# A change to a kernel

A Trainium2 kernel in raw Bass. Each change is traced through the code before it is run; then its result is given, and at the end why.

## The inputs

From the reference program:

~~~python
kernel_name = 'mk_xattn_ffn_d1_seqx_r2_e5b600'
~~~

The reference program's inputs, by name, type and shape:

~~~text
x: float32 [16, 224, 512]
ctx_768: float32 [16, 750, 384]
mask_BxS2_bk0: bool [16, 750]
L0_xattn_W_q: float32 [512, 512]
L0_xattn_W_k: float32 [384, 512]
L0_xattn_W_v: float32 [384, 512]
L0_xattn_W_o: float32 [512, 512]
L0_xattn_b_o: float32 [512]
L0_ffn_Wr: float32 [512, 8]
L0_ffn_W1: float32 [8, 512, 2048]
L0_ffn_W2: float32 [8, 2048, 512]
~~~

## The kernel

This version passes the check below. Parts that the changes do not touch are left out, as marked.

~~~python
from contextlib import ExitStack
import concourse.bass as bass
from concourse import mybir
F32 = mybir.dt.float32
F32R = mybir.dt.float32r
I32 = mybir.dt.int32
U32 = mybir.dt.uint32
U8 = mybir.dt.uint8
ALU = mybir.AluOpType
ACT = mybir.ActivationFunctionType
AX = mybir.AxisListType
B, S, D = 16, 224, 512
SK, DC = 750, 384
H, DH = 8, 64
E, F = 8, 2048
NTOK = B * S
CAP = 1120
R = 112
NT = NTOK // R
KC = 125
NKEY = 2 * KC
DCH, CCH = D // 128, DC // 128
HP = H // 2
# ... lines 24 to 26 left out
NPAIR = B // 2
TP = 4
# ... lines 29 to 34 left out
def f32(ap):
    return ap.bitcast(F32)
# ... lines 37 to 39 left out
def held(engine, passed, sem, value):
    engine.wait_ge(sem, value)
    engine.sem_inc(passed, 1)
def preamble(nc, T, A):
    with ExitStack() as ctx:
# ... lines 45 to 47 left out
        sem = lambda n: ctx.enter_context(nc.semaphore(n))
# ... lines 49 to 52 left out
        def _(sp):
            sp.dma_start(mrow[:], A["mask"]).then_inc(mask_in, 16)
            load_front(sp, T, A, 0)
            sp.dma_start(T["bias"][:], A["bo"].rearrange("(a n) -> a n", a=1).partition_broadcast(R)).then_inc(b_in, 16)
# ... lines 57 to 59 left out
        def _(pool):
            pool.memset(T["ident"][:], 0.0).then_inc(cleared, 1)
# ... lines 62 to 68 left out
        def _(dve):
# ... lines 70 to 82 left out
        def _(pe):
# ... lines 84 to 86 left out
def load_front(sp, T, A, p):
    x = A["x"].rearrange("(q t r) d -> q r t d", t=TP, r=R)[bass.ds(p, 1)]
    sp.dma_start(T["x_sb"][:], x.rearrange("o r t d -> (o r) t d")).then_inc(T["x_in"], 16)
    for b in range(2):
        c = A["ctx"].rearrange("(q b) (c r) d -> q b r c d", b=2, r=KC)[bass.ds(p, 1)]
        sp.dma_start(T["c_sb"][:, 2 * b:2 * b + 2, :],
                     c[:, b, :, SK // KC - 2:SK // KC, :].rearrange("o r c d -> (o r) c d")).then_inc(T["c_in"], 16)
def clear_dump_rows(sp, T, A):
# ... lines 95 to 139 stand in the diff
    return out
def attention_short(nc, T, A):
    with ExitStack() as ctx:
        def sb(name, shape, dt=F32):
            return ctx.enter_context(nc.sbuf_tensor(name, shape, dt))
        def psum(name):
            return ctx.enter_context(nc.psum_tensor(name, [128, 512], F32))
        def sem(name):
            return ctx.enter_context(nc.semaphore(name))
        x_sb, c_sb, x_in, c_in = T["x_sb"], T["c_sb"], T["x_in"], T["c_in"]
        m_sb, mb = sb("m_sb", [R, 2, NKEY], U8), sb("mask_bias", [R, 2, NKEY])
        xr = sb("x_res", [R, TP, D])
        xn2 = sb("xn2", [R, TP, D])
# ... lines 153 to 157 left out
        P = sb("probs", [R, 4, 2, NKEY])
        pT = [sb(f"pT_{k}", [KC, 2, 2 * S], F32R) for k in ("hi", "lo")]
        oT = [sb(f"oT_{k}", [128, HP, TP * R], F32R) for k in ("hi", "lo")]
# ... lines 161 to 163 left out
        ring_slots = [w_raw[:, 0, :], w_raw[:, 1, :]] + [idle[:, i * D:(i + 1) * D] for i in range(DCH * TP * R // D)]
        NS = len(ring_slots)
        lgT = sb("lgT", [E, TP * R])
        nmax, ssum, rsum = sb("nmax", [R, 4, 2]), sb("ssum", [R, 4, 2]), sb("rsum", [R, 4, 2])
        st1, mv1, rs1 = sb("st1", [R, TP, 6]), sb("mv1", [R, TP, 2]), sb("rs1", [R, TP])
        st2, mv2, rs2 = sb("st2", [R, TP, 6]), sb("mv2", [R, TP, 2]), sb("rs2", [R, TP])
        psS, psT = [psum("psS0"), psum("psS1")], [psum("psT0"), psum("psT1")]
        psO, psJ = [psum("psO0"), psum("psO1")], [psum("psJ0"), psum("psJ1")]
        m_in, xr_in = sem("m_in"), sem("xr_in")
        x2_out, xn2_out = sem("x2_out"), sem("xn2_out")
        proj_mm, proj_hi, proj_done = sem("proj_mm"), sem("proj_hi"), sem("proj_done")
        s_mm, masked, exped, recip, normed = sem("s_mm"), sem("masked"), sem("exped"), sem("recip"), sem("normed")
        t_mm, pt_hi, pt_lo = sem("t_mm"), sem("pt_hi"), sem("pt_lo")
        o_mm, o_hi, o_lo = sem("o_mm"), sem("o_hi"), sem("o_lo")
        st1_done, var1, eps1, rs1_done, xn_done = sem("st1_done"), sem("var1"), sem("eps1"), sem("rs1_done"), sem("xn_done")
        st2_done, var2, eps2, rs2_done, xn2_done = sem("st2_done"), sem("var2"), sem("eps2"), sem("rs2_done"), sem("xn2_done")
        biased, lg_copied, lg_t, mbias, zeros = sem("biased"), sem("lg_copied"), sem("lg_t"), sem("mbias"), sem("zeros")
        passed = sem("passed")
        w_in, w_hi, w_lo = [sem(f"w_in{i}") for i in range(NS)], sem("w_hi_done"), sem("w_lo_done")
        rows = lambda ap, p, t=TP: ap.rearrange("(q t r) d -> q r t d", t=t, r=R)[bass.ds(p, 1)].rearrange("o r t d -> (o r) t d")
# ... lines 184 to 234 stand in the diff
                pool.wait_ge(var_sem, n)
                nc.gpsimd.tensor_tensor(rs, mv, T["eps"][0:R, 0:cols], ALU.add).then_inc(e_sem, 1)
                pool.wait_ge(e_sem, n)
# ... lines 238 to 270 stand in the diff
                    nc.scalar.activation(cT[0][:, i, :], src[:, 0:TP * KC], ACT.Copy).then_inc(proj_hi, 1)
                elif kind == "v":
                    nc.scalar.activation(v_sb[0][:, i, :, 0:64], v_half(src, 0), ACT.Copy)
                    nc.scalar.activation(v_sb[0][:, i, :, 128:192], v_half(src, 1), ACT.Copy).then_inc(proj_hi, 1)
                elif kind == "q":
                    nc.scalar.activation(qz[0][0][0:64, i % 2, :], src[0:64, 0:TP * R], ACT.Copy)
# ... lines 277 to 286 stand in the diff
                            e = nc.scalar.activation(P[:, i % 4, it, :], P[:, i % 4, it, :], ACT.Exp,
                                                     bias=nmax[:, i % 4, it:it + 1], scale=-1.0,
                                                     accum_out=ssum[:, i % 4, it:it + 1])
                        e.then_inc(exped, 1)
                    elif kind == "t":
# ... lines 292 to 321 stand in the diff
                    a, h, o = src[:, 0:TP * KC], cT[0][:, i, :], cT[1][:, i, :]
                elif kind == "v":
                    nc.vector.tensor_tensor(v_sb[1][:, i, :, 0:64], v_half(src, 0), f32(v_sb[0][:, i, :, 0:64]), ALU.subtract)
                    a, h, o = v_half(src, 1), v_sb[0][:, i, :, 128:192], v_sb[1][:, i, :, 128:192]
                elif kind == "q":
                    nc.vector.tensor_tensor(qz[0][1][0:64, i % 2, :], src[0:64, 0:TP * R], f32(qz[0][0][0:64, i % 2, :]), ALU.subtract)
                    a, h, o = src[64:128, 0:TP * R], qz[1][0][64:128, i % 2, :], qz[1][1][64:128, i % 2, :]
                else:
                    a, h, o = src[:, 0:TP * KC], kT[0][:, i % 2, :], kT[1][:, i % 2, :]
                nc.vector.tensor_tensor(o, a, f32(h), ALU.subtract).then_inc(proj_done, 1)
            def front_stats(n, t):
                if t == 0:
                    dve.wait_ge(x_in, 16 * n)
                s = nc.vector.bn_stats(st1[:, t, :], x_sb[:, t, :])
                if t == TP - 1:
                    s.then_inc(st1_done, 1)
            def front_aggr(n):
                held(dve, passed, st1_done, n)
                for t in range(TP):
                    s = nc.vector.bn_aggr(mv1[:, t, :], st1[:, t, :])
                s.then_inc(var1, 1)
            def front_apply(n, t):
                if t == 0:
                    dve.wait_ge(rs1_done, n)
                s = nc.vector.tensor_scalar(x_sb[:, t, :], x_sb[:, t, :], mv1[:, t, 0:1], rs1[:, t:t + 1],
                                            ALU.subtract, ALU.mult)
                if t == TP - 1:
                    s.then_inc(xn_done, 1)
            def mask_bias(n):
# ... lines 351 to 377 stand in the diff
                        for it in range(2):
                            s = nc.vector.tensor_tensor_reduce(
# ... lines 380 to 418 stand in the diff
            for t in range(TP):
                front_apply(1, t)
# ... lines 421 to 441 stand in the diff
            def product(out, stationary, moving, n, first=True, last=True):
                for c in range(n):
                    for j, (a, b) in enumerate(((0, 0), (0, 1), (1, 0))):
                        mm = nc.tensor.matmul(out, stationary(a, c), moving(b, c), start=first and c == 0 and j == 0,
                                              stop=last and c == n - 1 and j == 2, skip_group_check=True)
                return mm
            def w(name):
# ... lines 449 to 465 stand in the diff
                        mm = nc.tensor.transpose(out[:, t * R:(t + 1) * R], x_sb[:, t, i * 128:(i + 1) * 128], ident[0:R, 0:R])
                elif kind == "fc":
                    pe.wait_ge(c_in, 32 * n)
# ... lines 469 to 509 stand in the diff
                            mm = product(psS[i % 2][0:R, it * NKEY:(it + 1) * NKEY],
                                         lambda k, c: qz[h][k][:, hp % 2, at:at + R],
                                         lambda k, c: kT[k][:, hp % 2, b * NKEY:(b + 1) * NKEY], 1)
# ... lines 513 to 519 stand in the diff
                                mm = nc.tensor.transpose(psT[i % 2][0:KC, c * S + it * R:c * S + (it + 1) * R],
                                                         P[:, i % 4, it, c * KC:(c + 1) * KC], ident[0:R, 0:R])
# ... lines 522 to 545 stand in the diff
    for h in range(H):
        out += [("q", h, 0), ("k", h, 0)]
        for it in range(2):
            out += [("s", h, it), ("pT", h, it), ("o", h, it)]
    for it in range(2):
        out += [("oT", 0, it), ("wo", 0, it), ("x2T", 0, it), ("lg", 0, it)]
    return out
def attention_general(nc, T, A):
    with ExitStack() as ctx:
        def sb(name, shape, dt=F32):
            return ctx.enter_context(nc.sbuf_tensor(f"g_{name}", shape, dt))
        def sem(name):
            return ctx.enter_context(nc.semaphore(f"g_{name}"))
        NK, HALF = SK // KC, SK // 2
        ORDER = general_order()
        w = sb("w", [128, WCH, D])
        wq, wk, wv, wo = (w[:, PARTS[name][0]:chunks_before(name), :] for name in ("wq", "wk", "wv", "wo"))
        x_sb, xr, xn2, c_sb = sb("x", [R, 2, D]), sb("xr", [R, 2, D]), sb("xn2", [R, 2, D]), sb("c", [KC, NK, DC])
        m_sb, mb, P = sb("m", [R, SK], U8), sb("mask_bias", [R, SK]), sb("probs", [R, SK])
        xT, cT = sb("xT", [128, DCH, 2 * R]), sb("cT", [128, CCH, SK])
        qT, kT, v_sb = sb("qT", [DH, 2 * R]), sb("kT", [DH, SK]), sb("v", [KC, NK, D])
        pT, o_sb, oT, x2T = sb("pT", [KC, NK, R]), sb("o", [R, 2, D]), sb("oT", [128, DCH, R]), sb("x2T", [128, DCH, R])
        nmin, ssum = sb("nmin", [R, 3]), sb("ssum", [R, 2])
        st, mv, rs = sb("st", [R, 2, 6]), sb("mv", [R, 2, 2]), sb("rs", [R, 2])
        ps = [ctx.enter_context(nc.psum_tensor(f"g_ps{i}", [128, 512], F32)) for i in range(2)]
        w_in, x_in, c_in, m_in, xr_in, out_done, xn2_out = (sem("w_in"), sem("x_in"), sem("c_in"), sem("m_in"), sem("xr_in"),
                                                            sem("out_done"), sem("xn2_out"))
        made, taken, step, masked, exped, normed = sem("made"), sem("taken"), sem("step"), sem("masked"), sem("exped"), sem("normed")
        passed = sem("passed")
        var, eps, rs_done, xn_done, x2_done, xn2_done = (sem("var"), sem("eps"), sem("rs_done"), sem("xn_done"), sem("x2_done"),
                                                         sem("xn2_done"))
# ... lines 577 to 580 left out
        def _(sp):
            sp.wait_ge(T["x_in"], 16)
            sp.wait_ge(T["c_in"], 32)
            for name, (at, n) in PARTS.items():
                sp.dma_start(w[:, at:at + n, :], A[name].rearrange("(c p) n -> p c n", p=128)).then_inc(w_in, 16)
            clear_dump_rows(sp, T, A)
            with sp.Fori(0, B) as b:
                rows = lambda ap: ap.rearrange("(q t r) d -> q r t d", t=2, r=R)[bass.ds(b, 1)].rearrange("o r t d -> (o r) t d")
                sp.wait_ge(taken, 1 + TAKEN * b)
                sp.dma_start(x_sb[:], rows(A["x"])).then_inc(x_in, 16)
                sp.dma_start(xr[:], rows(A["x"])).then_inc(xr_in, 16)
                sp.dma_start(c_sb[:], A["ctx"].rearrange("q (c r) d -> q r c d", r=KC)[bass.ds(b, 1)]
                             .rearrange("o r c d -> (o r) c d")).then_inc(c_in, 16)
                sp.dma_start(m_sb[:], A["mask"][bass.ds(b, 1), :].partition_broadcast(R)).then_inc(m_in, 16)
                sp.wait_ge(x2_done, 2 * b + 2)
                sp.dma_start(rows(A["out"][0:NTOK, :]), xr[:]).then_inc(out_done, 16)
                sp.wait_ge(xn2_done, 2 * b + 2)
                sp.dma_start(rows(A["xn2"]), xn2[:]).then_inc(xn2_out, 16)
# ... lines 599 to 601 left out
        def _(pool):
            def rstd(n, cols, v, r):
                pool.wait_ge(var, n)
                nc.gpsimd.tensor_tensor(r, v, T["eps"][0:R, 0:cols], ALU.add).then_inc(eps, 1)
                pool.wait_ge(eps, n)
                nc.gpsimd.tensor_tensor(r, r, T["mhalf"][0:R, 0:cols], ALU.pow).then_inc(rs_done, 1)
# ... lines 608 to 612 left out
        def _(act):
            with act.Fori(0, B) as b:
                for i in range(2 * H):
                    act.wait_ge(masked, 2 * H * b + i + 1)
                    nc.scalar.activation(P[:], P[:], ACT.Exp, bias=nmin[:, 2:3], scale=-1.0, accum_out=ssum[:, 0:1]).then_inc(exped, 1)
        @block.vector
        def _(dve):
            dve.sem_inc(taken, 1)
            with dve.Fori(0, B) as b:
# ... lines 622 to 634 left out
                for it in range(2):
                    nc.vector.tensor_scalar(x_sb[:, it, :], x_sb[:, it, :], mv[:, it, 0:1], rs[:, it:it + 1],
                                            ALU.subtract, ALU.mult).then_inc(xn_done, 1)
                dve.wait_ge(xr_in, 16 * b + 16)
                for it in range(2):
                    then(nc.vector.tensor_tensor(xr[:, it, :], xr[:, it, :], T["bias"][:], ALU.add))
                for n, (kind, i, it) in enumerate(ORDER):
# ... lines 642 to 645 left out
                    if kind == "xT":
                        last = nc.vector.tensor_copy(xT[:, i, :], ps[0][:, 0:2 * R])
                    elif kind == "cT":
                        nc.vector.tensor_copy(cT[:, i, 0:HALF], ps[0][:, 0:HALF])
                        last = nc.vector.tensor_copy(cT[:, i, HALF:SK], ps[1][:, 0:HALF])
# ... lines 651 to 657 left out
                    elif kind == "s":
# ... lines 659 to 663 left out
                        nc.vector.tensor_tensor(nmin[:, 2:3], nmin[:, 0:1], nmin[:, 1:2], ALU.min).then_inc(masked, 1)
# ... lines 665 to 676 left out
                    elif kind == "wo":
                        nc.vector.tensor_tensor(xr[:, it, :], ps[0][0:R, :], xr[:, it, :], ALU.add).then_inc(x2_done, 1)
# ... lines 679 to 682 left out
                        nc.vector.tensor_scalar(xn2[:, it, :], xr[:, it, :], mv[:, it, 0:1], rs[:, it:it + 1],
                                                ALU.subtract, ALU.mult).then_inc(xn2_done, 1)
# ... lines 685 to 687 left out
                        last = nc.vector.tensor_copy(T["logits"][:, :, bass.ds(2 * b + it, 1)].rearrange("p e o -> p (e o)"),
                                                     ps[0][0:R, 0:E])
                    if kind != "wo":
                        last.then_inc(taken, 1)
                assert done[0] == GSTEPS
        @block.tensor
        def _(pe):
# ... lines 695 to 699 left out
            pe.wait_ge(w_in, 64)
            with pe.Fori(0, B) as b:
                for n, (kind, i, it) in enumerate(ORDER):
                    pe.wait_ge(taken, 1 + TAKEN * b + sum(k != "wo" for k, _, _ in ORDER[:n]))
# ... lines 704 to 775 left out
def router(nc, T, A):
    with ExitStack() as ctx:
        def sb(name, shape, dt=F32):
            return ctx.enter_context(nc.sbuf_tensor(name, shape, dt))
        def sem(name):
            return ctx.enter_context(nc.semaphore(name))
# ... lines 782 to 787 left out
        ps = ctx.enter_context(nc.psum_tensor("count_ps", [128, 512], F32))
# ... lines 789 to 880 left out
        ge, above, tie, before = sb("ge", [R, E, NT]), sb("above", [R, E, NT]), sb("tie", [R, E, NT]), sb("before_t", [R, E, NT])
# ... lines 882 to 925 left out
            nc.tensor.matmul(ps[0:R, 0:E * NT], T["after"][:], flat(tie[:]), start=True, stop=False)
# ... lines 927 to 958 left out
        before, pos_i = T["before"], T["pos_i"]
# ... lines 960 to 1176 left out
                    mm = nc.tensor.transpose(psX[c % 2][:, at:at + m], xg[0:m, t, c * 128:(c + 1) * 128], T["ident"][0:m, 0:m])
# ... lines 1178 to 1222 left out
            nc.tensor.matmul(psI[0:R, 0:E * NT], T["after"][:], flat(T["keep"][:]), start=True, stop=False)
# ... lines 1224 to 1243 left out
        "ident": sb("ident", [128, 128]), "ones": sb("ones", [128, 1]), "mhalf": sb("mhalf", [128, TP]), "eps": sb("eps", [128, TP]),
# ... lines 1245 to 1264 left out
    T["w_in"] = [ctx.enter_context(nc.semaphore(f"w_in{i}")) for i in range(2)]
# ... lines 1266 to 1269 left out
    A = dict(x=x.rearrange("b s d -> (b s) d"), ctx=ctx, mask=mask.bitcast(U8).rearrange("(b k) -> b k", b=B), wq=wq, wk=wk, wv=wv, wo=wo,
             bo=bo, wr=wr, w1=w1, w2=w2, out=out)
    A["xn2"] = nc.dram_tensor("xn2_rows", [NTOK, D], F32, kind="Internal").ap()
    with ExitStack() as stack:
        T = persistent(nc, stack)
# ... lines 1275 to 1277 left out
            T["w_hi"], T["w_lo"] = sb("w_hi", [128, WCH, D], F32R), sb("w_lo", [128, WCH, D], F32R)
            T["bias"], T["wr"] = sb("bias", [R, D]), sb("wr", [128, DCH, E])
# ... lines 1280 to 1312 left out
~~~

## The check

Each version is built for the chip and then run in the instruction-level simulator with its race detector on. The run must end, and the outputs must be finite and agree with the reference within bounds. A version can fail by a data race, a semaphore race, a deadlock, NaN or inf, wrong values, a read of memory that it has not written, or a refusal by the build. The simulator fills memory that was never written with NaN and refuses most reads of bytes that still belong to an earlier tile.

## Change 1, to the kernel above

~~~diff
--- before.py
+++ after.py
@@ -95,45 +95,64 @@
     for a in range(CAPT):
         sp.dma_start(A["out"][NTOK + a * 128:NTOK + (a + 1) * 128, :].rearrange("r (a n) -> r a n", n=ZCOLS),
                      T["zrow"][:].unsqueeze(1).to_broadcast([128, D // ZCOLS, ZCOLS])).then_inc(T["dump_cleared"], 16)
-PARTS = {"wv": (0, CCH), "wq": (CCH, DCH), "wk": (CCH + DCH, CCH), "wo": (2 * CCH + DCH, DCH)}
+PARTS = {"wk": (0, CCH), "wq": (CCH, DCH), "wv": (CCH + DCH, CCH), "wo": (2 * CCH + DCH, DCH)}
 WCH = 2 * (CCH + DCH)
 def chunks_before(name):
     return PARTS[name][0] + PARTS[name][1]
-PRO_ORDER = [("fx", 0), ("fx", 1), ("fx", 2), ("fx", 3), ("fc", 0), ("fc", 1), ("fc", 2), ("v", 0), ("v", 1), ("q", 0), ("k", 0)]
-ITER_ORDER = [("v", 2), ("v", 3), ("q", 1), ("k", 1), ("q", 2), ("k", 2), ("q", 3), ("k", 3),
-              ("fx", 0), ("fx", 1), ("fx", 2), ("fx", 3), ("fc", 0), ("fc", 1), ("fc", 2), ("v", 0),
-              ("wo", 0), ("wo", 1), ("wo", 2), ("wo", 3), ("v", 1),
-              ("tt", 0), ("tt", 1), ("q", 0), ("tt", 2), ("tt", 3), ("k", 0), ("lg", 0)]
-SPLIT_AT = {("fc", 0): "wv", ("fc", 2): "wq", ("v", 1): "wk"}
-NPRO, NITER = len(PRO_ORDER), len(ITER_ORDER)
-SPLIT = ("fx", "fc", "v", "q", "k")
-HPRO = NPRO
-HITER = sum(k in SPLIT for k, _ in ITER_ORDER)
-LAST_ORDER = ITER_ORDER[:8] + [x for x in ITER_ORDER if x[0] in ("wo", "tt", "lg")]
 NU = 16
 LT = 3
-FRONT = [("fx", 0), ("fx", 1), ("fx", 2), ("fx", 3), ("fc", 0), ("fc", 1), ("fc", 2)]
-def steps(nxt):
-    out = [("s", 0), ("s", 1), ("v", 2), ("v", 3), ("s", 2)]
-    for u in range(3, NU):
-        if u in (3, 6, 10):
-            hp = {3: 1, 6: 2, 10: 3}[u]
-            out += [("q", hp), ("k", hp)]
-        out.append(("s", u))
-        out.append(("t", u - LT))
-        if u - LT - 1 >= 0:
-            out.append(("o", u - LT - 1))
-        if nxt and u > 10:
-            out.append(FRONT[u - 11])
-    out += [("t", 13), ("o", 12)] + FRONT[5:6] * nxt
-    out += [("t", 14), ("o", 13)] + FRONT[6:7] * nxt
-    out += [("t", 15), ("o", 14), ("o", 15)]
-    out += [("v", 0)] * nxt + [("wo", 0), ("wo", 1), ("wo", 2), ("wo", 3)]
-    out += [("v", 1)] * nxt + [("tt", 0), ("tt", 1)] + [("q", 0)] * nxt + [("tt", 2), ("tt", 3)]
-    out += [("k", 0)] * nxt + [("lg", 0)]
+PLACED = {
+    (0, "o"): [("q", 1)],
+    (1, "o"): [("k", 1), ("fs", 0), ("fs", 1)],
+    (2, "s"): [("v", 0)], (2, "o"): [("v", 1), ("fs", 2), ("fs", 3)],
+    (3, "t"): [("fa", 0)], (3, "o"): [("wo", 0)],
+    (4, "s"): [("wo", 1)], (4, "o"): [("fp", 0), ("v", 2)],
+    (5, "s"): [("v", 3)], (5, "o"): [("wo", 2), ("ap", 0)],
+    (6, "s"): [("fp", 1)], (6, "o"): [("wo", 3), ("ap", 1)],
+    (7, "s"): [("q", 2)], (7, "t"): [("ap", 2)], (7, "o"): [("k", 2)],
+    (8, "s"): [("ap", 3)], (8, "o"): [("q", 3), ("fp", 2)],
+    (9, "o"): [("k", 3), ("fp", 3)],
+    (10, "s"): [("tt", 0)], (10, "t"): [("fx", 0)], (10, "o"): [("tt", 1)],
+    (11, "s"): [("fx", 1)], (11, "t"): [("tt", 2)], (11, "o"): [("fx", 2)],
+    (12, "s"): [("tt", 3)], (12, "t"): [("fx", 3)], (12, "o"): [("fc", 0)],
+    (13, "s"): [("fc", 1)], (13, "t"): [("fc", 2)], (13, "o"): [("lg", 0)],
+    (14, "s"): [("lt", 0), ("q", 0)], (14, "o"): [("k", 0)],
+    (15, "s"): [("mb", 0)],
+}
+OF_PREVIOUS = ("wo", "ap", "tt", "lg", "lt")
+OF_NEXT = [("fx", 0), ("fx", 1), ("fx", 2), ("fx", 3), ("fc", 0), ("fc", 1), ("fc", 2), ("q", 0), ("k", 0),
+           ("fs", 0), ("fs", 1), ("fs", 2), ("fs", 3), ("fa", 0), ("fp", 0), ("fp", 1), ("fp", 2), ("fp", 3), ("mb", 0)]
+LAST_STEPS = [("t", -3), ("o", -4), ("t", -2), ("o", -3), ("wo", 0), ("t", -1), ("o", -2), ("wo", 1), ("o", -1), ("ap", 0),
+              ("wo", 2), ("ap", 1), ("tt", 0), ("wo", 3), ("ap", 2), ("tt", 1), ("ap", 3), ("tt", 2), ("tt", 3), ("lg", 0), ("lt", 0)]
+def steps(prev, nxt):
+    if prev and nxt is None:
+        return LAST_STEPS
+    out = []
+    for u in range(NU):
+        for kind, i in (("s", u), ("t", u - LT), ("o", u - LT - 1)):
+            if prev or i >= 0:
+                out.append((kind, i))
+            out += [x for x in PLACED.get((u, kind), []) if (prev or x[0] not in OF_PREVIOUS) and (nxt or x not in OF_NEXT)]
     return out
-def split_steps(nxt):
-    out = steps(nxt)
+PRO_ORDER = [("fc", 0), ("fc", 1), ("fc", 2), ("fx", 0), ("fx", 1), ("fx", 2), ("fx", 3), ("k", 0), ("q", 0)]
+SPLIT_AT = {("fx", 0): "wk", ("k", 0): "wq"}
+SPLIT_LATER = {("s", 0): ("wv", 0), ("s", 1): ("wv", 1), ("t", 0): ("wv", 2),
+               ("s", 4): ("wo", 0), ("s", 5): ("wo", 1), ("s", 6): ("wo", 2), ("s", 7): ("wo", 3)}
+RINGED = ("q", "k", "v", "fx", "fc", "wo", "tt", "lg")
+SPLIT = ("fx", "fc", "v", "q", "k")
+def ring_order(prev, nxt):
+    return [x for x in steps(prev, nxt) if x[0] in RINGED]
+NPRO, NITER, NFIRST = len(PRO_ORDER), len(ring_order(True, True)), len(ring_order(False, True))
+HITER = sum(k in SPLIT for k, _ in ring_order(True, True))
+assert (NPRO + NFIRST) == NITER and NITER % 2 == 0
+def ring_start(p):
+    if isinstance(p, int) and p == 0:
+        return NPRO
+    if isinstance(p, int) and p == NPAIR:
+        return NITER * (NPAIR - 1) + len(ring_order(True, False))
+    return NITER * p
+def with_order(src_steps):
+    out = list(src_steps)
     for n in range(len(out) - 1):
         if out[n][0] == "s" and out[n + 1][0] == "t":
             out[n], out[n + 1] = out[n + 1], out[n]
@@ -184,51 +203,60 @@
         def m_row(p, b):
             v = A["mask"].rearrange("(q b) k -> q b k", b=2)[bass.ds(p, 1)]
             return v[:, b, SK - NKEY:SK].partition_broadcast(R)
-        def order(nxt):
-            return ITER_ORDER if nxt else LAST_ORDER
-        def ring(p, nxt, kind, i):
-            return PRO_ORDER.index((kind, i)) if p is None else order(nxt).index((kind, i)) + NPRO + NITER * p
-        def bank(p, nxt, kind, i):
-            if kind == "tt":
-                return psT[i % 2]
-            return psJ[(PRO_ORDER.index((kind, i)) if p is None else order(nxt).index((kind, i)) + NPRO) % 2]
-        def hi_count(p, nxt, kind, i):
+        def index(p, prev, nxt, kind, i):
+            return (PRO_ORDER if p is None else ring_order(prev, nxt)).index((kind, i))
+        def ring(p, prev, nxt, kind, i):
+            return index(p, prev, nxt, kind, i) + (0 if p is None else ring_start(p))
+        def bank(p, prev, nxt, kind, i):
+            first = 0 if p is None or not isinstance(p, int) else ring_start(p)
+            return psJ[(first + index(p, prev, nxt, kind, i)) % 2]
+        def hi_count(p, prev, nxt, kind, i):
             if p is None:
                 return PRO_ORDER.index((kind, i)) + 1
-            return [x for x in order(nxt) if x[0] in SPLIT].index((kind, i)) + 1 + HPRO + HITER * p
+            return [x for x in ring_order(prev, nxt) if x[0] in SPLIT].index((kind, i)) + 1 + NPRO + HITER * p
         def v_half(src, h):
             return src[0:KC, 0:D].rearrange("p (a h d) -> p a h d", h=2, d=DH)[:, :, h, :]
+        def chunk_at(name, n):
+            return PARTS[name][0] + n
+        def unit(i):
+            return (i % NU) // 4, (i // 2) % 2, i % 2
         block = ctx.enter_context(nc.Block())
         @block.sync
         def _(sp):
             def load_mask(p):
                 for b in range(2):
                     sp.dma_start(m_sb[:, b, :], m_row(p, b)).then_inc(m_in, 16)
-            def iteration(p, nxt):
+            def load_ahead(p):
+                sp.wait_ge(proj_mm, ring_start(p) - 2)
+                load_front(sp, T, A, p + 1)
+                sp.wait_ge(mbias, p + 1)
+                load_mask(p + 1)
+            def rows_out(p, prev, nxt):
+                sp.wait_ge(proj_done, ring(p, prev, nxt, "wo", TP - 1) + 1)
+                sp.dma_start(rows(A["out"][0:NTOK, :], p - 1), xr[:]).then_inc(x2_out, 16)
+                sp.wait_ge(xn2_done, TP * p)
+                sp.dma_start(rows(A["xn2"], p - 1), xn2[:]).then_inc(xn2_out, 16)
+                sp.wait_ge(x2_out, 16 * p)
+                held(sp, passed, xn2_out, 16 * p)
+            def load_rows(p):
                 sp.dma_start(xr[:], rows(A["x"], p)).then_inc(xr_in, 16)
-                if nxt:
-                    sp.wait_ge(proj_mm, PRO_ORDER.index(("fc", CCH - 1)) + 1 if isinstance(p, int) and p == 0 else ring(p - 1, True, "fc", 2) + 1)
-                    load_front(sp, T, A, p + 1)
-                    sp.wait_ge(mbias, p + 1)
-                    load_mask(p + 1)
-                    if isinstance(p, int) and p == 0:
-                        clear_dump_rows(sp, T, A)
-                sp.wait_ge(proj_done, ring(p, nxt, "wo", TP - 1) + 1)
-                sp.dma_start(rows(A["out"][0:NTOK, :], p), xr[:]).then_inc(x2_out, 16)
-                sp.wait_ge(xn2_done, TP * p + TP)
-                sp.dma_start(rows(A["xn2"], p), xn2[:]).then_inc(xn2_out, 16)
-                sp.wait_ge(x2_out, 16 * p + 16)
-                held(sp, passed, xn2_out, 16 * p + 16)
             load_mask(0)
             for name, (at, n) in PARTS.items():
                 for c in range(at, at + n):
                     if c >= NS:
                         sp.wait_ge(w_lo, c - NS + 1)
                     sp.dma_start(ring_slots[c % NS], A[name][(c - at) * 128:(c - at + 1) * 128, :]).then_inc(w_in[c % NS], 16)
-            iteration(0, True)
+                if name == "wq":
+                    load_ahead(0)
+                    load_rows(0)
+            clear_dump_rows(sp, T, A)
             with sp.Fori(1, NPAIR - 1) as p:
-                iteration(p, True)
-            iteration(NPAIR - 1, False)
+                load_ahead(p)
+                rows_out(p, True, True)
+                load_rows(p)
+            rows_out(NPAIR - 1, True, False)
+            load_rows(NPAIR - 1)
+            rows_out(NPAIR, True, None)
         @block.gpsimd
         def _(pool):
             def rstd(n, var_sem, mv, rs, e_sem, out_sem, cols):
@@ -238,33 +266,39 @@
                 nc.gpsimd.tensor_tensor(rs, rs, T["mhalf"][0:R, 0:cols], ALU.pow).then_inc(out_sem, 1)
             def front_ln(n):
                 rstd(n, var1, mv1[:, :, 1], rs1[:, :], eps1, rs1_done, TP)
-            def iteration(p, nxt):
-                pool.wait_ge(xr_in, 16 * p + 16)
-                for t in range(TP):
-                    nc.gpsimd.tensor_tensor(xr[:, t, :], xr[:, t, :], T["bias"][:], ALU.add).then_inc(biased, 1)
+            def tail_ln(p, t):
+                rstd(TP * p - TP + t + 1, var2, mv2[:, t, 1:2], rs2[:, t:t + 1], eps2, rs2_done, 1)
+            def iteration(p, prev, nxt):
                 for u in range(NU):
                     pool.wait_ge(exped, NU * p + u + 1)
                     nc.gpsimd.tensor_tensor(rsum[:, u % 4, :], ssum[:, u % 4, :], T["minus_one"][0:R, :], ALU.pow).then_inc(recip, 1)
                     pool.wait_ge(recip, NU * p + u + 1)
                     nc.gpsimd.tensor_tensor(P[:, u % 4], P[:, u % 4], rsum[:, u % 4, :].unsqueeze(2).to_broadcast([R, 2, NKEY]),
                                             ALU.mult).then_inc(normed, 1)
-                    if nxt and u == TP:
+                    if nxt and u == 3:
                         front_ln(p + 2)
-                for t in range(TP):
-                    rstd(TP * p + t + 1, var2, mv2[:, t, 1:2], rs2[:, t:t + 1], eps2, rs2_done, 1)
+                    if prev and u in (4, 5, 6, 7):
+                        tail_ln(p, u - 4)
+                    if u in (11, 12, 13, 14):
+                        t = u - 11
+                        if t == 0:
+                            pool.wait_ge(xr_in, 16 * p + 16)
+                        nc.gpsimd.tensor_tensor(xr[:, t, :], xr[:, t, :], T["bias"][:], ALU.add).then_inc(biased, 1)
             front_ln(1)
             for h in range(2):
                 for k in range(2):
                     nc.gpsimd.memset(f32(qz[h][k][:]), 0.0).then_inc(zeros, 1)
-            iteration(0, True)
+            iteration(0, False, True)
             with pool.Fori(1, NPAIR - 1) as p:
-                iteration(p, True)
-            iteration(NPAIR - 1, False)
+                iteration(p, True, True)
+            iteration(NPAIR - 1, True, False)
+            for t in range(TP):
+                tail_ln(NPAIR, t)
         @block.scalar
         def _(act):
-            def split_hi(p, nxt, kind, i):
-                act.wait_ge(proj_mm, ring(p, nxt, kind, i) + 1)
-                src = bank(p, nxt, kind, i)
+            def split_hi(p, prev, nxt, kind, i):
+                act.wait_ge(proj_mm, ring(p, prev, nxt, kind, i) + 1)
+                src = bank(p, prev, nxt, kind, i)
                 if kind == "fx":
                     nc.scalar.activation(xT[0][:, i, :], src[:, 0:TP * R], ACT.Copy).then_inc(proj_hi, 1)
                 elif kind == "fc":
@@ -277,10 +311,14 @@
                     nc.scalar.activation(qz[1][0][64:128, i % 2, :], src[64:128, 0:TP * R], ACT.Copy).then_inc(proj_hi, 1)
                 else:
                     nc.scalar.activation(kT[0][:, i % 2, :], src[:, 0:TP * KC], ACT.Copy).then_inc(proj_hi, 1)
-            def iteration(p, nxt):
-                for kind, i in split_steps(nxt):
+            def split_weight(name, n):
+                c = chunk_at(name, n)
+                act.wait_ge(w_in[c % NS], 16 * (c // NS + 1))
+                nc.scalar.activation(T["w_hi"][:, c, :], ring_slots[c % NS], ACT.Copy).then_inc(w_hi, 1)
+            def iteration(p, prev, nxt):
+                for kind, i in with_order(steps(prev, nxt)):
                     if kind in SPLIT:
-                        split_hi(p, nxt, kind, i)
+                        split_hi(p, prev, nxt, kind, i)
                     elif kind == "s":
                         act.wait_ge(masked, NU * p + i + 1)
                         for it in range(2):
@@ -292,30 +330,28 @@
                         act.wait_ge(t_mm, NU * p + i + 1)
                         nc.scalar.activation(pT[0][:, i % 2, :], psT[i % 2][0:KC, 0:2 * S], ACT.Copy).then_inc(pt_hi, 1)
                     elif kind == "o" and i % 2:
-                        j, hp, b = i // 2, i // 4, (i // 2) % 2
-                        act.wait_ge(o_mm, NU // 2 * p + j + 1)
-                        nc.scalar.activation(oT[0][:, hp, b * S:(b + 1) * S], psO[j % 2][:, 0:S], ACT.Copy).then_inc(o_hi, 1)
-            def split_weight(name):
-                at, n = PARTS[name]
-                for c in range(at, at + n):
-                    act.wait_ge(w_in[c % NS], 16 * (c // NS + 1))
-                    nc.scalar.activation(T["w_hi"][:, c, :], ring_slots[c % NS], ACT.Copy).then_inc(w_hi, 1)
+                        hp, b, _ = unit(i)
+                        act.wait_ge(o_mm, NU // 2 * p + i // 2 + 1)
+                        nc.scalar.activation(oT[0][:, hp, b * S:(b + 1) * S], psO[i // 2 % 2][:, 0:S], ACT.Copy).then_inc(o_hi, 1)
+                    if not prev and (kind, i) in SPLIT_LATER:
+                        split_weight(*SPLIT_LATER[kind, i])
             for kind, i in PRO_ORDER:
                 if (kind, i) in SPLIT_AT:
-                    split_weight(SPLIT_AT[kind, i])
-                if kind == "v" and i == 0:
+                    for n in range(PARTS[SPLIT_AT[kind, i]][1]):
+                        split_weight(SPLIT_AT[kind, i], n)
+                if kind == "q":
                     act.wait_ge(zeros, 6)
-                split_hi(None, True, kind, i)
-            split_weight("wo")
-            iteration(0, True)
+                split_hi(None, False, True, kind, i)
+            iteration(0, False, True)
             with act.Fori(1, NPAIR - 1) as p:
-                iteration(p, True)
-            iteration(NPAIR - 1, False)
+                iteration(p, True, True)
+            iteration(NPAIR - 1, True, False)
+            iteration(NPAIR, True, None)
         @block.vector
         def _(dve):
-            def split_lo(p, nxt, kind, i):
-                dve.wait_ge(proj_hi, hi_count(p, nxt, kind, i))
-                src = bank(p, nxt, kind, i)
+            def split_lo(p, prev, nxt, kind, i):
+                dve.wait_ge(proj_hi, hi_count(p, prev, nxt, kind, i))
+                src = bank(p, prev, nxt, kind, i)
                 if kind == "fx":
                     a, h, o = src[:, 0:TP * R], xT[0][:, i, :], xT[1][:, i, :]
                 elif kind == "fc":
@@ -351,27 +387,29 @@
                 dve.wait_ge(m_in, 32 * n)
                 nc.vector.tensor_scalar(mb[:], m_sb[:], 1.0, BIG, ALU.subtract, ALU.mult).then_inc(mbias, 1)
                 dve.wait_ge(mbias, n)
-            def tail_stats(p, nxt, t):
-                dve.wait_ge(proj_mm, ring(p, nxt, "wo", t) + 1)
+            def tail_stats(p, prev, nxt, t):
+                at = ring(p, prev, nxt, "wo", t) + 1
+                dve.wait_ge(proj_mm, at)
                 if t == 0:
-                    dve.wait_ge(biased, TP * p + TP)
-                nc.vector.tensor_tensor(xr[:, t, :], bank(p, nxt, "wo", t)[0:R, :], xr[:, t, :], ALU.add).then_inc(proj_done, 1)
-                dve.wait_ge(proj_done, ring(p, nxt, "wo", t) + 1)
+                    dve.wait_ge(biased, TP * p)
+                nc.vector.tensor_tensor(xr[:, t, :], bank(p, prev, nxt, "wo", t)[0:R, :], xr[:, t, :], ALU.add).then_inc(proj_done, 1)
+                dve.wait_ge(proj_done, at)
                 nc.vector.bn_stats(st2[:, t, :], xr[:, t, :]).then_inc(st2_done, 1)
-                held(dve, passed, st2_done, TP * p + t + 1)
+                held(dve, passed, st2_done, TP * p - TP + t + 1)
                 nc.vector.bn_aggr(mv2[:, t, :], st2[:, t, :]).then_inc(var2, 1)
             def tail_apply(p, t):
-                dve.wait_ge(rs2_done, TP * p + t + 1)
+                dve.wait_ge(rs2_done, TP * p - TP + t + 1)
                 nc.vector.tensor_scalar(xn2[:, t, :], xr[:, t, :], mv2[:, t, 0:1], rs2[:, t:t + 1],
                                         ALU.subtract, ALU.mult).then_inc(xn2_done, 1)
-            def iteration(p, nxt):
-                for kind, i in steps(nxt):
+            def split_weight(name, n):
+                c = chunk_at(name, n)
+                dve.wait_ge(w_hi, c + 1)
+                nc.vector.tensor_tensor(T["w_lo"][:, c, :], ring_slots[c % NS], f32(T["w_hi"][:, c, :]),
+                                        ALU.subtract).then_inc(w_lo, 1)
+            def iteration(p, prev, nxt):
+                for kind, i in steps(prev, nxt):
                     if kind in SPLIT:
-                        split_lo(p, nxt, kind, i)
-                        if nxt and (kind, i) == ("v", 1):
-                            tail_apply(p, TP - 1)
-                        if nxt and (kind, i) == ("k", 0):
-                            mask_bias(p + 2)
+                        split_lo(p, prev, nxt, kind, i)
                     elif kind == "s":
                         held(dve, passed, s_mm, NU * p + i + 1)
                         b = (i // 2) % 2
@@ -380,39 +418,43 @@
                                 out=P[:, i % 4, it, :], in0=psS[i % 2][0:R, it * NKEY:(it + 1) * NKEY], in1=mb[:, b, :],
                                 scale=SCALE, scalar=BIG, op0=ALU.add, op1=ALU.min, accum_out=nmax[:, i % 4, it:it + 1])
                         s.then_inc(masked, 1)
-                        if nxt and 1 <= i <= TP:
-                            front_stats(p + 2, i - 1)
-                        if nxt and i == TP + 1:
-                            front_aggr(p + 2)
-                        if nxt and TP + 3 <= i <= 2 * TP + 2:
-                            front_apply(p + 2, i - TP - 3)
                     elif kind == "t":
                         dve.wait_ge(pt_hi, NU * p + i + 1)
                         nc.vector.tensor_tensor(pT[1][:, i % 2, :], psT[i % 2][0:KC, 0:2 * S], f32(pT[0][:, i % 2, :]),
                                                 ALU.subtract).then_inc(pt_lo, 1)
                     elif kind == "o" and i % 2:
-                        j, hp, b = i // 2, i // 4, (i // 2) % 2
-                        dve.wait_ge(o_hi, NU // 2 * p + j + 1)
-                        nc.vector.tensor_tensor(oT[1][:, hp, b * S:(b + 1) * S], psO[j % 2][:, 0:S],
+                        hp, b, _ = unit(i)
+                        dve.wait_ge(o_hi, NU // 2 * p + i // 2 + 1)
+                        nc.vector.tensor_tensor(oT[1][:, hp, b * S:(b + 1) * S], psO[i // 2 % 2][:, 0:S],
                                                 f32(oT[0][:, hp, b * S:(b + 1) * S]), ALU.subtract).then_inc(o_lo, 1)
+                    elif kind == "fs":
+                        front_stats(p + 2, i)
+                    elif kind == "fa":
+                        front_aggr(p + 2)
+                    elif kind == "fp":
+                        front_apply(p + 2, i)
+                    elif kind == "mb":
+                        mask_bias(p + 2)
                     elif kind == "wo":
-                        tail_stats(p, nxt, i)
-                        if i:
-                            tail_apply(p, i - 1)
-                        if i == TP - 1 and not nxt:
-                            tail_apply(p, i)
+                        tail_stats(p, prev, nxt, i)
+                    elif kind == "ap":
+                        tail_apply(p, i)
                     elif kind == "tt":
-                        dve.wait_ge(proj_mm, ring(p, nxt, "tt", i) + 1)
-                        src = bank(p, nxt, "tt", i)[:, 0:DCH * R].rearrange("p (c r) -> p c r", c=DCH)
+                        dve.wait_ge(proj_mm, ring(p, prev, nxt, "tt", i) + 1)
+                        src = bank(p, prev, nxt, "tt", i)[:, 0:DCH * R].rearrange("p (c r) -> p c r", c=DCH)
                         nc.vector.tensor_copy(x2T[:, :, i * R:(i + 1) * R], src).then_inc(proj_done, 1)
                     elif kind == "lg":
-                        dve.wait_ge(proj_mm, ring(p, nxt, "lg", 0) + 1)
-                        src = bank(p, nxt, "lg", 0)
+                        dve.wait_ge(proj_mm, ring(p, prev, nxt, "lg", 0) + 1)
+                        src = bank(p, prev, nxt, "lg", 0)
                         nc.vector.tensor_copy(lgT[:], src[0:E, 0:TP * R]).then_inc(lg_copied, 1)
-                        dve.wait_ge(lg_t, p + 1)
+                    elif kind == "lt":
+                        dve.wait_ge(lg_t, p)
+                        src = bank(p, prev, nxt, "lg", 0)
                         nc.vector.tensor_copy(
-                            T["logits"][:, :, bass.ds(p * TP, TP)].rearrange("p e t -> p t e"),
+                            T["logits"][:, :, bass.ds(p * TP - TP, TP)].rearrange("p e t -> p t e"),
                             src[0:R, TP * R:TP * R + TP * E].rearrange("p (t e) -> p t e", e=E)).then_inc(proj_done, 1)
+                    if not prev and (kind, i) in SPLIT_LATER:
+                        split_weight(*SPLIT_LATER[kind, i])
             for t in range(TP):
                 front_stats(1, t)
             front_aggr(1)
@@ -421,21 +463,16 @@
             for k in range(2):
                 nc.vector.memset(f32(v_sb[k][:, :, :, 64:128]), 0.0).then_inc(zeros, 1)
             mask_bias(1)
-            def split_weight(name):
-                at, n = PARTS[name]
-                for c in range(at, at + n):
-                    dve.wait_ge(w_hi, c + 1)
-                    nc.vector.tensor_tensor(T["w_lo"][:, c, :], ring_slots[c % NS], f32(T["w_hi"][:, c, :]),
-                                            ALU.subtract).then_inc(w_lo, 1)
             for kind, i in PRO_ORDER:
                 if (kind, i) in SPLIT_AT:
-                    split_weight(SPLIT_AT[kind, i])
-                split_lo(None, True, kind, i)
-            split_weight("wo")
-            iteration(0, True)
+                    for n in range(PARTS[SPLIT_AT[kind, i]][1]):
+                        split_weight(SPLIT_AT[kind, i], n)
+                split_lo(None, False, True, kind, i)
+            iteration(0, False, True)
             with dve.Fori(1, NPAIR - 1) as p:
-                iteration(p, True)
-            iteration(NPAIR - 1, False)
+                iteration(p, True, True)
+            iteration(NPAIR - 1, True, False)
+            iteration(NPAIR, True, None)
         @block.tensor
         def _(pe):
             ident = T["ident"]
@@ -449,17 +486,15 @@
                 at, n = PARTS[name]
                 return [T["w_hi"][:, at:at + n, :], T["w_lo"][:, at:at + n, :]]
             wq, wk, wv, wo = w("wq"), w("wk"), w("wv"), w("wo")
-            def proj(p, nxt, kind, i, n):
-                at = ring(p, nxt, kind, i)
-                out = bank(p, nxt, kind, i)
-                if (p is not None or at >= 2) and (kind, i) not in (("tt", 0), ("tt", 1)):
-                    last = {("q", 0): ("wo", TP - 1), ("k", 0): ("v", 1), ("tt", 2): ("tt", 0),
-                            ("tt", 3): ("tt", 1)}.get((kind, i)) if p is not None else None
-                    pe.wait_ge(proj_done, ring(p, nxt, *last) + 1 if last else at - 1)
-                if p is None and (kind, i) in (("v", 0), ("q", 0), ("k", 0)):
+            def proj(p, prev, nxt, kind, i, n):
+                at = ring(p, prev, nxt, kind, i)
+                out = bank(p, prev, nxt, kind, i)
+                if p is not None or at >= 2:
+                    pe.wait_ge(proj_done, at - 1)
+                if p is None and kind in ("q", "k"):
                     pe.wait_ge(w_lo, chunks_before("w" + kind))
-                if isinstance(p, int) and p == 0 and (kind, i) == ("wo", 0):
-                    pe.wait_ge(w_lo, WCH)
+                if kind == "v" and not prev:
+                    pe.wait_ge(w_lo, chunks_before("wv"))
                 if kind == "fx":
                     pe.wait_ge(xn_done, n)
                     for t in range(TP):
@@ -469,41 +504,40 @@
                     for j in range(TP):
                         mm = nc.tensor.transpose(out[:, j * KC:(j + 1) * KC], c_sb[:, j, i * 128:(i + 1) * 128], ident[0:KC, 0:KC])
                 elif kind == "v":
-                    if i == 0:
-                        pe.wait_ge(proj_done, ring(p, nxt, "fc", CCH - 1) + 1)
                     mm = product(out[0:KC, :], lambda k, c: cT[k][:, c, i * KC:(i + 1) * KC], lambda k, c: wv[k][:, c, :], CCH)
                 elif kind == "q":
+                    if i == 0:
+                        pe.wait_ge(proj_done, ring(p, prev, nxt, "fx", DCH - 1) + 1)
                     mm = product(out[:, 0:TP * R], lambda k, c: wq[k][:, c, i * 128:(i + 1) * 128], lambda k, c: xT[k][:, c, :], DCH)
                 elif kind == "k":
+                    if i == 0:
+                        pe.wait_ge(proj_done, ring(p, prev, nxt, "fc", CCH - 1) + 1)
                     mm = product(out[:, 0:TP * KC], lambda k, c: wk[k][:, c, i * 128:(i + 1) * 128], lambda k, c: cT[k][:, c, :], CCH)
                 elif kind == "wo":
                     if i == 0:
-                        pe.wait_ge(o_lo, NU // 2 * p + NU // 2)
+                        pe.wait_ge(w_lo, WCH)
+                    if i % 2 == 0:
+                        pe.wait_ge(o_lo, NU // 2 * p - 1 + i // 2)
                     mm = product(out[0:R, :], lambda k, c: oT[k][:, c, i * R:(i + 1) * R], lambda k, c: wo[k][:, c, :], HP)
                 elif kind == "tt":
-                    pe.wait_ge(xn2_done, TP * p + i + 1)
+                    pe.wait_ge(xn2_done, TP * p - TP + i + 1)
                     for c in range(DCH):
                         mm = nc.tensor.transpose(out[:, c * R:(c + 1) * R], xn2[:, i, c * 128:(c + 1) * 128], ident[0:R, 0:R])
                 else:
-                    pe.wait_ge(proj_done, ring(p, nxt, "tt", TP - 1) + 1)
+                    pe.wait_ge(proj_done, ring(p, prev, nxt, "tt", TP - 1) + 1)
                     for c in range(DCH):
                         mm = nc.tensor.matmul(out[0:E, 0:TP * R], T["wr"][:, c, :], x2T[:, c, :], start=c == 0, stop=c == DCH - 1)
                 mm.then_inc(proj_mm, 1)
-                if kind == "lg":
-                    held(pe, passed, lg_copied, p + 1)
-                    for t in range(TP):
-                        mm = nc.tensor.transpose(out[0:R, TP * R + t * E:TP * R + (t + 1) * E], lgT[:, t * R:(t + 1) * R], ident[0:E, 0:E])
-                    mm.then_inc(lg_t, 1)
-            def iteration(p, nxt):
-                for kind, i in steps(nxt):
-                    hp, b, h = i // 4, (i // 2) % 2, i % 2
+            def iteration(p, prev, nxt):
+                for kind, i in steps(prev, nxt):
+                    hp, b, h = unit(i)
+                    early = not prev and i < 2
                     if kind == "s":
                         if i == 0:
-                            first = isinstance(p, int) and p == 0
-                            pe.wait_ge(proj_done, (ring(None, True, "k", 0) if first else ring(p - 1, True, "k", 0)) + 1)
+                            pe.wait_ge(proj_done, ring_start(p))
                         elif i % 4 == 0:
-                            pe.wait_ge(proj_done, ring(p, nxt, "k", hp) + 1)
-                        if i >= 2:
+                            pe.wait_ge(proj_done, ring(p, prev, nxt, "k", hp) + 1)
+                        if not early:
                             pe.wait_ge(masked, NU * p + i - 1)
                         for it in range(2):
                             at = b * S + it * R
@@ -513,7 +547,7 @@
                         mm.then_inc(s_mm, 1)
                     elif kind == "t":
                         pe.wait_ge(normed, NU * p + i + 1)
-                        if i >= 2:
+                        if not early:
                             pe.wait_ge(pt_lo, NU * p + i - 1)
                         for c in range(2):
                             for it in range(2):
@@ -522,24 +556,31 @@
                         mm.then_inc(t_mm, 1)
                     elif kind == "o":
                         pe.wait_ge(pt_lo, NU * p + i + 1)
-                        if i == 2:
-                            pe.wait_ge(proj_done, ring(p, nxt, "v", 3) + 1)
-                        if i % 2 == 0 and i >= 4:
+                        if i in (0, 2):
+                            pe.wait_ge(proj_done, ring(p, prev, nxt, "v", i + 1) + 1)
+                        if i % 2 == 0 and (prev or i >= 4):
                             pe.wait_ge(o_lo, NU // 2 * p + i // 2 - 1)
                         mm = product(psO[(i // 2) % 2][:, 0:S], lambda k, c: v_sb[k][:, 2 * b + c, hp, h * DH:h * DH + 128],
                                      lambda k, c: pT[k][:, i % 2, c * S:(c + 1) * S], 2, first=h == 0, last=h == 1)
                         if h:
                             mm.then_inc(o_mm, 1)
-                    else:
-                        proj(p, nxt, kind, i, p + 2)
+                    elif kind in RINGED:
+                        proj(p, prev, nxt, kind, i, p + 2)
+                    elif kind == "lt":
+                        out = bank(p, prev, nxt, "lg", 0)
+                        held(pe, passed, lg_copied, p)
+                        for t in range(TP):
+                            mm = nc.tensor.transpose(out[0:R, TP * R + t * E:TP * R + (t + 1) * E], lgT[:, t * R:(t + 1) * R], ident[0:E, 0:E])
+                        mm.then_inc(lg_t, 1)
             for kind, i in PRO_ORDER:
-                if kind == "v" and i == 0:
+                if kind == "q":
                     pe.wait_ge(zeros, 6)
-                proj(None, True, kind, i, 1)
-            iteration(0, True)
+                proj(None, False, True, kind, i, 1)
+            iteration(0, False, True)
             with pe.Fori(1, NPAIR - 1) as p:
-                iteration(p, True)
-            iteration(NPAIR - 1, False)
+                iteration(p, True, True)
+            iteration(NPAIR - 1, True, False)
+            iteration(NPAIR, True, None)
 GSTEPS = 5 + 2 * H + 2
 def general_order():
     out = [("xT", c, 0) for c in range(DCH)] + [("cT", c, 0) for c in range(CCH)] + [("v", j, 0) for j in range(SK // KC)]
~~~

### Trace

1. The hunks, in order.
 - PARTS swaps wk and wv. New tables PLACED, LAST_STEPS, SPLIT_LATER; SPLIT_AT gets new entries. The `psJ` ring order, NPRO, NITER and ring_start are new.
 - `ring`, `bank` and `hi_count` take `prev`. tt leaves `psT` for `psJ`.
 - sync: weight DMAs with `load_ahead(0)` and `load_rows(0)` after wq. Touches x_sb, c_sb, m_sb, xr, and w_in, w_lo, proj_mm, mbias.
 - gpsimd: bias add at u=11..14; `tail_ln` for the previous pair at u=4..7.
 - scalar: wv and wo weight splits move into iteration 0, through SPLIT_LATER (w_in, w_hi, ring_slots).
 - vector: fs/fa/fp/mb/ap/lt become steps; weight splits move the same way (w_lo).
 - tensor: `proj` gets one ring wait, plus w_lo waits for q, k, v and wo; lt becomes its own step; tail counts shift by one pair.

2. Ring arithmetic. `ring_order(True, True)` reads q1 0, k1 1, v0 2, v1 3, wo0 4, wo1 5, v2 6, v3 7, wo2 8, wo3 9, q2 10, k2 11, q3 12, k3 13, tt0 14, fx0 15, tt1 16, fx1 17, tt2 18, fx2 19, tt3 20, fx3 21, fc0 22, fc1 23, fc2 24, lg 25, q0 26, k0 27. NITER is 28. Dropping wo, tt and lg leaves NFIRST 19, and NPRO is 9, so `assert (NPRO + NFIRST) == NITER and NITER % 2 == 0` holds. ring_start gives 9, 28, 56, ..., 196 and, for p=8, 196+19=215. For a register p, `bank` uses 0, and 28p is even, so the parity agrees.

3. Does the bank wait protect lg, whose bank is used twice? lg has index 25, and its proj_done comes only at lt. k0 (27) has the same parity and waits `proj_done, at - 1` = 28p+26, the count that includes lt. lt sits before q0 in every engine's order, so the DVE increments keep ring order. Closed by `pe.wait_ge(proj_done, at - 1)`.

4. Prologue front. `load_ahead(0)` waits proj_mm >= 9-2 = 7, which counts fc0..fc2 and fx0..fx3, all the readers of c_sb and x_sb on PE. For p=1 it waits 26, which includes fc2 (count 25). m_sb is reloaded after mbias >= p+1. These overwrites are ordered.

5. Weight ring, NS = 2 + 4·448//512 = 5. wk is chunks 0-2, wq 3-6, wv 7-9, wo 10-13. In the prologue, ACT and DVE split wk before fx0 and wq before k0. DMA of chunk 5 waits w_lo 1 and chunk 6 waits w_lo 2; both come from the wk split, which needs only chunks 0 and 1. After the prologue w_lo is 7. Chunks 7, 8, 9 wait w_lo 3, 4, 5 and load. q0 waits `chunks_before("wq")` = 7, and k0 waits 3. All satisfied. What `idle` aliases is on left-out lines; it is not needed below.

6. Prologue end: PE issues k0 (index 7) and q0 (8) after fx3; ACT and DVE take each in turn. k0's fc wait is proj_done 3, q0's fx wait is 7, from DVE fx splits ahead of them. proj_done reaches 9, equal to `ring_start(0)`, so PE's s0 starts.

7. Iteration 0, `steps(False, True)`. For u=0, t(-3) and o(-4) are skipped, but the placed items still follow, since the `out += [...]` line stands outside the `i >= 0` test. The list begins: s0, q1, s1, k1, fs0, fs1, s2, v0, v1, fs2, fs3, s3, t0, fa0, s4, t1, o0, ... The (1,"o") entries land after s1, and (2,"s") puts v0 right after s2. t0 exists only at u=3, because `("t", u - LT)` with LT=3.

8. When are the wv chunks split? `SPLIT_LATER = {("s", 0): ("wv", 0), ("s", 1): ("wv", 1), ("t", 0): ("wv", 2), ...}`. On ACT and DVE:
 - after s0: chunk 7, w_hi 8, w_lo 8
 - after s1: chunk 8, w_hi 9, w_lo 9
 - after t0: chunk 9, w_hi 10, w_lo 10

9. What does v0 wait for? In `proj`: `if kind == "v" and not prev: pe.wait_ge(w_lo, chunks_before("wv"))`. PARTS["wv"] is (7, 3), so the value is 10. At PE's v0, w_lo can be at most 9 unless the split after t0 has run on both ACT and DVE.

10. Can ACT reach t0 without v0? `with_order` swaps only an adjacent s followed by t. Here it makes s3,t0 into t0,s3; v0 and v1 still stand ahead. ACT at v0 runs `act.wait_ge(proj_mm, ring(...) + 1)`: ring = 9+2 = 11, so it waits for 12. PE's proj_mm holds 9 from the prologue plus q1 and k1, that is 11. The twelfth increment is v0's own `mm.then_inc(proj_mm, 1)`, on PE behind the w_lo wait.

11. Can DVE get past? DVE at v0 waits `proj_hi, hi_count`: 2+1+9 = 12, which only ACT's v0 copy supplies. Even if DVE ran on, its chunk 9 split waits w_hi 10 from ACT. Is any other incrementer of w_lo printed? Only `split_weight`, with the prologue calls for wk and wq and the SPLIT_LATER calls. Nothing else brings w_lo from 9 to 10.

12. Could t0 itself run from PE? In PE order, t0 comes after v0 and v1, so t_mm does not advance either. The cycle is PE v0 -> w_lo 10 -> DVE/ACT split after t0 -> ACT v0 copy -> proj_mm 12 -> PE v0. ScalarE and VectorE run in order, and the PE wait holds its stream. No timing breaks it.

13. Remaining places, briefly. wo0 waits w_lo 14; its last chunk split follows s7 in iteration 0 and wo starts in iteration 1, so that is sound. The tail counts `TP * p - TP + t + 1` give 1..4 for p=1 and 29..32 for p=8, matching the gpsimd `tail_ln`. `biased` >= TP·p for the wo of iteration p matches four adds per earlier iteration. `rows_out` reaches proj_done for wo3, and then load_rows refills xr after both output DMAs. None of these is reached before the cycle.

14. Before the stall, is there an earlier race? By then only s0..s2, q1 and k1 have run: psS alternates with a `masked` wait from s2, P slots 0..2 are fresh, and the q1 and k1 slots (i%2 = 1) differ from those read by s0..s2. Nothing printed fails first.

15. Weighing: the one certain fault is the wait for all three wv chunks at v0, while the third chunk's split is scheduled one unit later, behind v0 on ACT and DVE. It holds on every schedule in the first iteration. The forecast is that PE, ACT and DVE stop at v0, with w_lo at 9.

Verdict before the run: it deadlocks (chance of passing: 3 in 100).

### Result

The version deadlocked.

~~~text
DeadlockException: Deadlock detected!
simulate(): machine quiescent with 53 timeline(s) still parked — deadlock:
  core 0 I-1198: parked on SemWait { wait: SyncWait { sync_type: semaphore, id: 115, ant_name: Some("proj_hi"), wait_mode: sem_ge_imm, wait_value: Some(12), wait_reg: None }, receive_overhead_ns: 7 }
  core 0 I-2083: parked on SemWait { wait: SyncWait { sync_type: semaphore, id: 150, ant_name: Some("w_lo_done"), wait_mode: sem_ge_imm, wait_value: Some(10), wait_reg: None }, receive_overhead_ns: 29 }
[cut]
~~~

## Trying a fix

Steps 9 to 12 found it: `proj_hi` 12 is VectorE's wait at v0, `w_lo_done` 10 TensorE's; the rest is cut. The repair must split wv chunk 2 before v0, so `SPLIT_LATER` gets key s2, keeping v0's placement and full wait. The wo splits precede their wait.

~~~diff
--- before.py
+++ after.py
@@ -137,5 +137,5 @@
 PRO_ORDER = [("fc", 0), ("fc", 1), ("fc", 2), ("fx", 0), ("fx", 1), ("fx", 2), ("fx", 3), ("k", 0), ("q", 0)]
 SPLIT_AT = {("fx", 0): "wk", ("k", 0): "wq"}
-SPLIT_LATER = {("s", 0): ("wv", 0), ("s", 1): ("wv", 1), ("t", 0): ("wv", 2),
+SPLIT_LATER = {("s", 0): ("wv", 0), ("s", 1): ("wv", 1), ("s", 2): ("wv", 2),
                ("s", 4): ("wo", 0), ("s", 5): ("wo", 1), ("s", 6): ("wo", 2), ("s", 7): ("wo", 3)}
 RINGED = ("q", "k", "v", "fx", "fc", "wo", "tt", "lg")
~~~

In both orders s2 stands directly before v0, and `with_order` swaps nothing there. Chunk 9's DMA needs only w_lo 5, and s2 on TensorE needs only masked 1, so w_lo reaches 10 without v0. The chunk order stays 7, 8, 9, 10, so the counts hold. The risk is a second fault in the unrun pipeline, above all what `idle` aliases on left-out lines now that splits run inside iteration 0; the printed counts argue against one. Chance of passing: 88 in 100.

The patched version failed with a data race.

~~~text
RaceCondition: Single-core race (core 0)
WRITE(mask_bias) without proper synchronization with prior op READ(mask_bias) which is DVE instruction #165, but this WRITE is only synchronized with DVE instructions through #158.
Prior Instruction I-1346 : DVE TENSOR_TENSOR_REDUCE_ADD_MIN out=[dt.float32@probs_set+1750:[[2000, 112], [1, 250]], dt.float32@nmax_set+7:[[8, 112], [1, 1]]] in=[dt.float32@psS1_set+250:[[512, 112], [1, 250]], dt.float32@mask_bias_set+250:[[500, 112], [1, 250]], 340282346638528860000000000000000000000, -0.125] isa_opcode=174 verify=True op_name=TENSOR_TENSOR_REDUCE_ADD_MIN rd1_en=True subdim=0 shape=CustomDveShape.TTSS imm2=0.0 row=1 perf_max=0 stateful=False 
[cut]
~~~

### A second try, on top of the first

The first fault is gone: no wait at v0 is reported, and a race that the deadlock hid now shows. `mask_bias` writes `mb` on VectorE, ordered only behind VectorE #158, while #165 still reads it. That reader fills `probs` at 1750, which is 3·500 + 250, and reads `mb` at 250: slot 3 and b = 1, the second half of an s step, s15 where mb follows at once. The message is cut after that reader. Before the change `mask_bias` ran at k0, after wo, whose `o_lo` count reaches back past every s. The line `(15, "s"): [("mb", 0)]` removed that chain, and `m_in` does not reach back to s15. The repair waits at mb for masked NU·p + NU, which s15's last instruction raises.

~~~diff
--- before.py
+++ after.py
@@ -435,4 +435,5 @@
                         front_apply(p + 2, i)
                     elif kind == "mb":
+                        dve.wait_ge(masked, NU * p + NU)
                         mask_bias(p + 2)
                     elif kind == "wo":
~~~

VectorE alone raises masked, sixteen times an iteration, and s15 precedes mb, so the wait ends without another engine and orders all earlier readers of `mb`. Later increments come after it in program order. The other moved VectorE steps write buffers whose readers are already covered through TensorE or GpSimd counts. The remaining risk is a fault that only shows from iteration 1 on, in the tail steps of the previous pair or on left-out lines. Chance of passing: 85 in 100.

The patched version passed the check.

The pass confirms both edits: the first run ended the deadlock with the new key alone, the second ended the race with the `masked` wait added. The patched version was not run on a chip. The patch cures both faults and keeps the change's placement of v0 and mb. At mb VectorE now waits for its own s15 to complete, and in iteration 0 the split of wv chunk 2 stands before v0. The first try was wrong that the printed counts argue against a second fault: the printed lines hold no wait that orders mb behind s15. The race detector reports that second fault; the run does not show that a chip would overwrite `mb` early. The printed code shows no other place to mend.

## Why change 1 failed

An engine whose stream stands at a wait does not reach its later split until that wait ends, so if that wait itself needs that split, directly or through other engines, it never ends. The Trainium skill's PSUM page states that ScalarE and VectorE queues are strict FIFO. Before the change, `SPLIT_AT` put all of wv ahead of fc0 in the prologue, so v0 found its chunks split. A chip would hang too, as a circular semaphore wait is met on no schedule.

The second fault has its own rule: to the race detector, program order on one compute engine other than TensorE does not by itself order a compute instruction's write behind an earlier compute instruction's read of the same bytes. A wait or an explicit drain has to reach that read's completion, directly or through other engines, and a step moved away from such a chain needs another wait or drain that reaches it.

The trace in hindsight. The forecast was right. Steps 8 to 12 decided it, and the message bears them out.

Step 4 is false in "which includes fc2 (count 25)". For p=1 the preceding ring is iteration 0 without wo, tt and lg, so fc2 has ring index 9 + 16 = 25 and count 26. The wait for 26 still covers it, exactly. Step 14 is too narrow in "only s0..s2, q1 and k1 have run": that is PE's work, while fs0, fs1 and the split of chunks 7 and 8 can run by then as well.

The first result left open the tail counts of step 13, which lie beyond the stall. The patched version ran through them and passed. The trace did not examine the place of mb after s15, and there the stall had hidden a race, so "the one certain fault" in step 15 holds only up to the stall. Step 5 left the aliasing of `idle` open, on left-out lines; the finding does not rest on it.

To carry over. When weight splits are moved into a step list shared by several engines, check for each consumer's wait value that every counted split stands ahead of that consumer's own step on the engines that make the splits. When a step that overwrites a buffer is moved, check also which wait now orders it behind the buffer's last reader, on the same engine too.
